# A change to a kernel

A Trainium2 kernel in raw Bass. Each change is traced through the code before it is run; then its result is given, and at the end why.

## The inputs

From the reference program:

~~~python
kernel_name = 'mk_seq_preln_d1_jaxref_r8_4b14d4'
_drawn_inputs = setup_inputs
def setup_inputs(seed: int=0):
    np.random.seed(seed)
    _w = jnp.asarray
    def _L0_attn_setup():
        import jax, jax.numpy as jnp
        import numpy as np
        HEADS = 16
        def _fm(t):
            return jax.nn.elu(t) + 1.0
        key = jax.random.key(seed)
        ks = jax.random.split(key, 9)
        B, N, D = (4, 1024, 128)
        s = 1.0 / np.sqrt(D)
        return {'x': jax.random.normal(ks[0], (B, N, D), dtype=jnp.float32), 'wq': jax.random.normal(ks[1], (D, D), dtype=jnp.float32) * s, 'bq': jnp.zeros((D,), dtype=jnp.float32), 'wk': jax.random.normal(ks[2], (D, D), dtype=jnp.float32) * s, 'bk': jnp.zeros((D,), dtype=jnp.float32), 'wv': jax.random.normal(ks[3], (D, D), dtype=jnp.float32) * s, 'bv': jnp.zeros((D,), dtype=jnp.float32), 'wo': jax.random.normal(ks[4], (D, D), dtype=jnp.float32) * s, 'bo': jnp.zeros((D,), dtype=jnp.float32)}
    _L0_attn_in = _L0_attn_setup()
    def _L0_ffn_setup():
        import jax, jax.numpy as jnp
        import numpy as np
        B, S, D, E, F = (2, 256, 128, 8, 512)
        key = jax.random.key(seed)
        ks = jax.random.split(key, 4)
        return {'hidden_states': jax.random.normal(ks[0], (B, S, D), dtype=jnp.float32), 'Wr': jax.random.normal(ks[1], (D, E), dtype=jnp.float32) * (1.0 / np.sqrt(D)), 'W1': jax.random.normal(ks[2], (E, D, F), dtype=jnp.float32) * (1.0 / np.sqrt(D)), 'b1': jnp.zeros((E, F), dtype=jnp.float32), 'W2': jax.random.normal(ks[3], (E, F, D), dtype=jnp.float32) * (1.0 / np.sqrt(F)), 'b2': jnp.zeros((E, D), dtype=jnp.float32)}
    _L0_ffn_in = _L0_ffn_setup()
    _d = {'L0_attn_x': _L0_attn_in['x'], 'L0_attn_wq': _L0_attn_in['wq'], 'L0_attn_bq': _L0_attn_in['bq'], 'L0_attn_wk': _L0_attn_in['wk'], 'L0_attn_bk': _L0_attn_in['bk'], 'L0_attn_wv': _L0_attn_in['wv'], 'L0_attn_bv': _L0_attn_in['bv'], 'L0_attn_wo': _L0_attn_in['wo'], 'L0_attn_bo': _L0_attn_in['bo'], 'L0_ffn_Wr': _L0_ffn_in['Wr'], 'L0_ffn_W1': _L0_ffn_in['W1'], 'L0_ffn_b1': _L0_ffn_in['b1'], 'L0_ffn_W2': _L0_ffn_in['W2'], 'L0_ffn_b2': _L0_ffn_in['b2']}
    _x0 = _d['L0_attn_x']
    _d['L0_attn_x'] = jax.random.normal(jax.random.fold_in(jax.random.key(seed), 1), (4, 512, 128), dtype=_x0.dtype)
    del _x0
    return _d
def setup_inputs(seed=0):
    import zlib
    import numpy as np
    out = dict(_drawn_inputs(seed))
    spreads = {'L0_attn_bq': (0.0, 2.0),
     'L0_attn_bk': (0.0, 2.0),
     'L0_attn_bv': (0.0, 0.1),
     'L0_attn_bo': (0.0, 0.1),
     'L0_ffn_b1': (0.0, 0.314),
     'L0_ffn_b2': (0.0, 0.1)}
    factors = {}
    for name, (base, spread) in spreads.items():
        noise = np.random.default_rng([zlib.crc32(name.encode()), seed]).standard_normal(out[name].shape)
        drawn = base * np.exp(spread * noise) if base else spread * noise
        out[name] = jnp.asarray(drawn.astype(out[name].dtype))
    for name, factor in factors.items():
        out[name] = (out[name] * factor).astype(out[name].dtype)
    return out
~~~

## The kernel

This version passes the check below. Parts that the changes do not touch are left out, as marked.

~~~python
from contextlib import ExitStack
import concourse.bass as bass
from concourse import mybir
F32 = mybir.dt.float32
F16 = mybir.dt.float16
BF16 = mybir.dt.bfloat16
I32 = mybir.dt.int32
U32 = mybir.dt.uint32
ALU = mybir.AluOpType
ACT = mybir.ActivationFunctionType
AX_X = mybir.AxisListType.X
P = 128
HEADS = 16
LN_EPS = 1e-5
DEN_EPS = 1e-6
WARM_START = 14
WARM_ROUTING = 36
def preln_linear_attention_moe(nc, x, wq, bq, wk, bk, wv, bv, wo, bo, Wr, W1, b1, W2, b2, out):
    B, N, D = x.shape
    E, _, F = W1.shape
    assert D == P and N % P == 0 and F % P == 0
    J = N // P
    T = B * J
    TOK = B * N
    HD = D // HEADS
    FC = F // P
    SLOT_TILES = T + E - 1
    RING = 4
    PROB, NUMBER = D, D + 1
    TAIL = D + 4
    ROW = D + TAIL
    REGION = TOK + P
    NV = D + 1
    CNT = 64
    ND = D + HEADS
    SKIP = 2 * TOK
    FAR = (E + 1) * REGION
    with ExitStack() as ctx:
        def sb(name, shape, dt=F32):
            return ctx.enter_context(nc.sbuf_tensor(name, shape, dt))
        def ps(name, shape, dt=F32):
            return ctx.enter_context(nc.psum_tensor(name, shape, dt))
        def sem(name):
            return ctx.enter_context(nc.semaphore(name))
        rows_dram = nc.dram_tensor("routed_rows", [(E + 1) * REGION, ROW], F32, kind="Internal").ap()
        x_sb = sb("x_sb", [P, T, D])
# ... lines 47 to 50 left out
        w1_sb = sb("w1_sb", [P, E, F])
        w2_sb = sb("w2_sb", [P, E, FC, D])
        b1_rows = sb("b1_rows", [E * FC, P])
        b1_sb = sb("b1_sb", [P, E * FC])
        b2_sb = sb("b2_sb", [P, E * D])
        bias_in = sb("bias_in", [P, 4 * D])
        bias_hi = sb("bias_hi", [P, 4 * D], BF16)
        bias_mid = sb("bias_mid", [P, 4 * D], BF16)
        bias_lo = sb("bias_lo", [P, 4 * D], BF16)
        bias_r1 = sb("bias_r1", [P, 4 * D])
        bias_r2 = sb("bias_r2", [P, 4 * D])
        bias_p0 = sb("bias_p0", [P, 4 * D], BF16)
        bias_p1 = sb("bias_p1", [P, 4 * D], BF16)
        bias_rows = sb("bias_rows", [P, 4 * D], BF16)
        ident = sb("ident", [P, P])
        head_mask = sb("head_mask", [P, D])
        head_sel = sb("head_sel", [P, HEADS])
        before = sb("before", [P, P], F16)
        ones16 = sb("ones16", [P, P], F16)
# ... lines 70 to 82 left out
        rs1 = sb("rs1", [P, T])
        nmr1 = sb("nmr1", [P, T])
        xn = sb("xn", [P, T, D])
# ... lines 86 to 111 left out
        rk_m = sb("rk_m", [P, T, E])
# ... lines 113 to 136 left out
        pair56 = ps("bank56", [P, 2, 512])
        bank = {i: ps(f"bank{i}", [P, 512]) for i in (0, 1, 4, 7)}
# ... lines 139 to 141 left out
        q_ps = bank[1]
        kv_ps = pair23[:].rearrange("p a (j c) -> p (a j) c", j=2)
        ks_ps = bank[4]
        hT_ps = bank[4]
        nd_ps = pair56[:].rearrange("p a (j c) -> p (a j) c", j=2)
        scT_ps = bank[7]
        lg_ps = bank[7]
        rk_ps = bank[7]
        b1_ps = bank[5]
        cnt_ps = bank[7]
        warm_ps = bank[0]
        tT_ps = [bank[0], bank[4]]
        hid_ps = [bank[2], bank[3]]
        y_ps = [bank[5], bank[6]]
        x_in = [sem(f"x_in{b}") for b in range(B)]
        wq_in, wkv_in, bias_in_s, wo_in, wr_in = sem("wq_in"), sem("wkv_in"), sem("bias_in_s"), sem("wo_in"), sem("wr_in")
        b1_in, b2_in, w1_in, w2_in = sem("b1_in"), sem("b2_in"), sem("w1_in"), sem("w2_in")
        pool_set, pool_const = sem("pool_set"), sem("pool_const")
        dve_const, bias_ch, bias_done = sem("dve_const"), sem("bias_ch"), sem("bias_done")
        st1_s, mv1_s, ve1_s, rs1_s, nmr1_s, xn_s = sem("st1_s"), sem("mv1_s"), sem("ve1_s"), sem("rs1_s"), sem("nmr1_s"), sem("xn_s")
        xnT_mm, xnT_s = sem("xnT_mm"), sem("xnT_s")
        q_mm, eq_s, q_s = sem("q_mm"), sem("eq_s"), sem("q_s")
        kv_mm, ek_s, k_s, v_s = sem("kv_mm"), sem("ek_s"), sem("k_s"), sem("v_s")
        ks_mm, kvd_s = sem("ks_mm"), sem("kvd_s")
        nd_mm, den_s, zed_s, sc_s = sem("nd_mm"), sem("den_s"), sem("zed_s"), sem("sc_s")
        scT_mm, scT_s = sem("scT_mm"), sem("scT_s")
# ... lines 168 to 170 left out
        lg_mm, lmax_s, lm_s, pick_s, first_s, onehot_s, total_s = (sem("lg_mm"), sem("lmax_s"), sem("lm_s"), sem("pick_s"),
                                                                  sem("first_s"), sem("onehot_s"), sem("total_s"))
        ex_s, exsum_s, prob_s = sem("ex_s"), sem("exsum_s"), sem("prob_s")
        rk_mm, rkm_s, rank_s, slot_s, number_s = sem("rk_mm"), sem("rkm_s"), sem("rank_s"), sem("slot_s"), sem("number_s")
# ... lines 175 to 184 left out
        x_v = x.rearrange("b (p j) d -> b p j d", j=J)
        out_flat = out.rearrange("b n d -> (b n) d")
        def tiles(b):
            return slice(b * J, (b + 1) * J)
        def tile_values(engine, table, i, n, top):
            cols = table[0:1, i:i + n] if isinstance(i, int) else table[0:1, bass.ds(i, n)]
            return nc.values_load_multi_w_load_instructions(
                cols, engines=[engine], min_val=0, max_val=top,
                skip_runtime_bounds_check_because="sums of counts of tokens and tiles, which the shapes bound")[1]
        def pad_experts(eng, engine, experts):
            eng.wait_ge(number_s, 2)
            eng.wait_ge(pad_at_s, 1)
            for at in tile_values(engine, pad_at, experts[0], len(experts), (E + 1) * REGION - P):
                eng.dma_start(rows_dram[bass.ds(at, P), :], pad_rows[:]).then_inc(pads_out, 16)
        @block.sync
        def _(sp):
            for b in range(B):
                sp.dma_start(x_sb[:, tiles(b), :], x_v[b]).then_inc(x_in[b], 16)
            sp.dma_start(wo_sb[:], wo).then_inc(wo_in, 16)
            sp.dma_start(wr_sb[:], Wr).then_inc(wr_in, 16)
            sp.dma_start(b1_rows[:], b1.rearrange("e (c p) -> (e c) p", p=P)).then_inc(b1_in, 16)
            for h in range(2):
                es = slice(h * E // 2, (h + 1) * E // 2)
                sp.dma_start(w1_sb[:, es, :], W1[es].rearrange("e d f -> d e f")).then_inc(w1_in, 16)
            for e in range(E):
                sp.dma_start(w2_sb[:, e], W2[e].rearrange("(c p) d -> p c d", p=P)).then_inc(w2_in, 16)
            sp.dma_start(b2_sb[:], b2.rearrange("e d -> (e d)").partition_broadcast(P)).then_inc(b2_in, 16)
            pad_experts(sp, mybir.EngineType.SP, range(E // 2))
            def first_rows(i, n):
                return tile_values(mybir.EngineType.SP, tile_start, i, n, (E + 1) * REGION - P)
            def load_h(at, r, transposed):
                if transposed is not None:
                    sp.wait_ge(tT_mm, transposed)
                sp.dma_start(slot_h[:, r, :], rows_dram[bass.ds(at, P), 0:D]).then_inc(slot_h_in[r], 16)
            def load_x(at, r, old):
                if old is not None:
                    sp.wait_ge(y_out[r], old)
                sp.dma_start(slot_x[:, r, :], rows_dram[bass.ds(at, P), D:ROW]).then_inc(slot_x_in[r], 16)
            sp.wait_ge(tile_start_s, 1)
            sp.wait_ge(rows_out, 16 * T)
            sp.wait_ge(pads_out, 16 * E)
            at = first_rows(0, RING)
            for i in range(RING):
                load_h(at[i], i, None)
            load_x(at[0], 0, None)
            ahead = first_rows(RING, RING - 1)
            for i in range(RING - 1):
                load_h(ahead[i], i, i + 1)
                load_x(at[i + 1], i + 1, None)
            loops = (SLOT_TILES - 2 * RING + 1) // RING
            with sp.Fori(0, loops) as m:
                at = first_rows(m * RING + RING, RING + 3)
                for r in range(RING):
                    load_h(at[r + 3], (r + 3) % RING, m * RING + r + RING)
                    load_x(at[r], r, m * 16 + 16)
            done = (loops + 1) * RING
            at = first_rows(done, SLOT_TILES - done)
            for i in range(done, SLOT_TILES):
                if i + 3 < SLOT_TILES:
                    load_h(at[i + 3 - done], (i + 3) % RING, i + 4 - RING)
                load_x(at[i - done], i % RING, i // RING * 16)
            for r in range(RING):
                sp.wait_ge(y_out[r], 16 * ((SLOT_TILES - r + RING - 1) // RING))
        @block.gpsimd
        def _(pool):
            n = [0]
            def cleared(ins):
                n[0] += 1
                ins.then_inc(pool_set, 1)
                pool.wait_ge(pool_set, n[0])
            def select(t, pattern, cm, op, fill, base=0):
                return pool.affine_select(out=t, in_=t, compare_op=op, fill=fill, base=base, pattern=pattern,
                                          channel_multiplier=cm)
            cleared(pool.memset(ident[:], 0.0))
            select(ident[:], [[-1, P]], 1, ALU.not_equal, 1.0).then_inc(pool_const, 1)
            pool.memset(minus_half[:], -0.5).then_inc(pool_const, 1)
            def ln_scale(b, mv_s, mv, ve_s, ve, nm, rs_s, rs):
                pool.wait_ge(mv_s, J * (b + 1))
                pool.tensor_scalar(ve[:, tiles(b)], mv[:, tiles(b), 1], LN_EPS, None, ALU.add).then_inc(ve_s, 1)
                pool.tensor_scalar(nm[:, tiles(b)], mv[:, tiles(b), 0], -1.0, None, ALU.mult).then_inc(ve_s, 1)
                pool.wait_ge(ve_s, 2 * (b + 1))
                pool.tensor_tensor(rs[:, tiles(b)], ve[:, tiles(b)], minus_half[:], ALU.pow).then_inc(rs_s, 1)
                pool.wait_ge(rs_s, b + 1)
            def ln1(b):
                ln_scale(b, mv1_s, mv1, ve1_s, ve1, nm1, rs1_s, rs1)
                pool.tensor_tensor(nmr1[:, tiles(b)], nm1[:, tiles(b)], rs1[:, tiles(b)], ALU.mult).then_inc(nmr1_s, 1)
            def ln2(b):
                if b == B - 1:
                    pool.wait_ge(ve2_s, 2 * (b + 1))
                    pool.tensor_tensor(rs2[:, tiles(b)], ve2[:, tiles(b)], minus_half[:], ALU.pow).then_inc(rs2_s, 1)
                    return
                ln_scale(b, mv2_s, mv2, ve2_s, ve2, nm2, rs2_s, rs2)
                for t in range(b * J, (b + 1) * J):
                    pool.tensor_scalar(rows[:, t, 0:D], rows[:, t, D:2 * D], nm2[:, t:t + 1], rs2[:, t:t + 1],
                                       ALU.add, ALU.mult).then_inc(h_s, 1)
            def scatter_rows(b):
                pool.wait_ge(slot_s, b + 1)
# ... lines 282 to 288 left out
            def scatter_output(i):
                r = i % RING
                pool.wait_ge(y_s, i + 1)
                pool.indirect_dma_start(
                    out=out_flat,
                    out_offset=bass.IndirectOffsetOnAxis(ap=slot_x[:, r, NUMBER:NUMBER + 1].bitcast(U32), axis=0),
                    in_=y_sb[:, r, :], in_offset=None, bounds_check=TOK - 1, oob_is_err=False)\
                    .then_inc(y_out[r], 16)
# ... lines 297 to 320 left out
            pool.iota(tile_thr[:], pattern=[[0, E], [P, T]], base=0, channel_multiplier=0,
                      allow_small_or_imprecise_dtypes=True).then_inc(pool_const, 1)
            pool.iota(tile_no[:], pattern=[[1, SLOT_TILES], [0, E]], base=0, channel_multiplier=0,
                      allow_small_or_imprecise_dtypes=True).then_inc(pool_const, 1)
            pool.wait_ge(number_s, 1)
            ln2(0)
# ... lines 327 to 332 left out
            scatter_rows(3)
            for i in range(SLOT_TILES):
                scatter_output(i)
        @block.scalar
        def _(act):
            act.dma_start(wq_sb[:], wq).then_inc(wq_in, 16)
            for i, bias in enumerate((bq, bk, bv, bo)):
                act.dma_start(bias_in[:, i * D:(i + 1) * D], bias.partition_broadcast(P)).then_inc(bias_in_s, 16)
            act.dma_start(wkv_sb[:, 0:D], wk).then_inc(wkv_in, 16)
            act.dma_start(wkv_sb[:, D:2 * D], wv).then_inc(wkv_in, 16)
            def normalise(b):
                act.wait_ge(x_in[b], 16)
                act.wait_ge(nmr1_s, b + 1)
                for t in range(b * J, (b + 1) * J):
                    act.activation(xn[:, t, :], x_sb[:, t, :], ACT.Identity, bias=nmr1[:, t:t + 1],
                                   scale=rs1[:, t:t + 1]).then_inc(xn_s, 1)
            def copy_xnT(b):
                act.wait_ge(xnT_mm, b + 1)
                act.copy(xnT[:, tiles(b), :], xnT_ps[:].rearrange("p (j d) -> p j d", j=J)).then_inc(xnT_s, 1)
            def exp_q(b):
                act.wait_ge(q_mm, b + 1)
                act.activation(e_q[:, b, :], q_ps[:], ACT.Exp, bias=-1.0).then_inc(eq_s, 1)
            def exp_k_copy_v(b):
                for h in range(2):
                    act.wait_ge(kv_mm, 2 * b + h + 1)
                    ts = slice(b * J + 2 * h, b * J + 2 * h + 2)
                    kv = kv_ps[:, 2 * h:2 * h + 2, :]
                    act.activation(e_k[:, ts, :], kv[:, :, 0:D], ACT.Exp, bias=-1.0).then_inc(ek_s, 1)
                    act.copy(v_sb[:, ts, 0:D], kv[:, :, D:2 * D]).then_inc(v_s, 1)
            def copy_scT(b):
                act.wait_ge(scT_mm, b + 1)
                act.copy(scT[:, tiles(b), :], scT_ps[:].rearrange("p (j d) -> p j d", j=J)).then_inc(scT_s, 1)
            def copy_hT(b):
                act.wait_ge(hT_mm, b + 1)
                act.copy(hT[:, tiles(b), :], hT_ps[:].rearrange("p (j d) -> p j d", j=J)).then_inc(hT_s, 1)
            def exp_logits(b):
                act.wait_ge(lm_s, b + 1)
                act.activation(ex[:, tiles(b), :], lm[:, tiles(b), :], ACT.Exp).then_inc(ex_s, 1)
            normalise(0)
            for s in range(B + 2):
                if s < B:
                    copy_xnT(s)
                    exp_q(s)
                    if s + 1 < B:
                        normalise(s + 1)
                if s >= 2:
                    copy_hT(s - 2)
                if s < B:
                    exp_k_copy_v(s)
                if 1 <= s <= B:
                    copy_scT(s - 1)
                if s >= 2:
                    exp_logits(s - 2)
            act.wait_ge(b1_mm, 1)
            act.copy(b1_sb[:], b1_ps[:, 0:E * FC]).then_inc(b1_s, 1)
            act.preload_act_table(ACT.Gelu)
            pad_experts(act, mybir.EngineType.Activation, range(E // 2, E))
            def copy_tT(i, r, k):
                act.wait_ge(tT_mm, i + 1)
                act.copy(tT[:, r, :], tT_ps[k][:, 0:P]).then_inc(tT_s, 1)
            def gelu(i, k):
                act.wait_ge(hid_mm, i + 1)
                act.wait_ge(b1st_s, i + 1)
                for c in range(FC):
                    act.activation(hid[:, k, c, :], hid_ps[k][:, c * P:(c + 1) * P], ACT.Gelu,
                                   bias=b1_st[:, k, c:c + 1]).then_inc(hid_s, 1)
            copy_tT(0, 0, 0)
            copy_tT(1, 1, 1)
# ... lines 401 to 413 left out
        def _(dve):
# ... lines 415 to 418 left out
            dve.memset(rows[:, :, 2 * D:ROW], 0.0).then_inc(dve_const, 1)
            dve.memset(pad_rows[:], 0.0).then_inc(dve_const, 1)
            def moments(t0, src, st_s, st, mv_s, mv):
                for t in range(t0, t0 + J):
                    dve.bn_stats(st[:, t, :], src[:, t, :]).then_inc(st_s, 1)
                for t in range(t0, t0 + J):
                    dve.wait_ge(st_s, t + 1)
                    dve.bn_aggr(mv[:, t, :], st[:, t, :]).then_inc(mv_s, 1)
            def moments1(b):
                dve.wait_ge(x_in[b], 16)
                moments(b * J, x_sb, st1_s, st1, mv1_s, mv1)
            def bias_parts():
                c = [0]
                def step(ins):
                    c[0] += 1
                    ins.then_inc(bias_ch, 1)
                    dve.wait_ge(bias_ch, c[0])
                dve.wait_ge(bias_in_s, 64)
                step(dve.tensor_scalar(bias_in[:, 0:2 * D], bias_in[:, 0:2 * D], 1.0, None, ALU.add))
                step(dve.tensor_copy(bias_hi[:], bias_in[:]))
                step(dve.tensor_tensor(bias_r1[:], bias_in[:], bias_hi[:], ALU.subtract))
                step(dve.tensor_copy(bias_mid[:], bias_r1[:]))
                step(dve.tensor_tensor(bias_r2[:], bias_r1[:], bias_mid[:], ALU.subtract))
                step(dve.tensor_copy(bias_lo[:], bias_r2[:]))
                dve.wait_ge(pool_const, 1)
                step(dve.tensor_scalar(bias_p0[:], bias_hi[:], ident[:, 0:1], None, ALU.mult))
                step(dve.scalar_tensor_tensor(out=bias_p1[:], in0=bias_mid[:], scalar=ident[:, 1:2], in1=bias_p0[:],
                                              op0=ALU.mult, op1=ALU.add))
                dve.scalar_tensor_tensor(out=bias_rows[:], in0=bias_lo[:], scalar=ident[:, 2:3], in1=bias_p1[:],
                                         op0=ALU.mult, op1=ALU.add).then_inc(bias_done, 1)
            def feature_q(b):
                dve.wait_ge(eq_s, b + 1)
                dve.scalar_tensor_tensor(out=qT[:, b, :], in0=e_q[:, b, :], scalar=1.0, in1=q_ps[:], op0=ALU.min,
                                         op1=ALU.max).then_inc(q_s, 1)
            def feature_k(b):
                for h in range(2):
                    ts = slice(b * J + 2 * h, b * J + 2 * h + 2)
                    kv = kv_ps[:, 2 * h:2 * h + 2, :]
                    dve.wait_ge(v_s, 2 * b + h + 1)
                    dve.scalar_tensor_tensor(out=k_sb[:, ts, :], in0=e_k[:, ts, :], scalar=1.0, in1=kv[:, :, 0:D],
                                             op0=ALU.min, op1=ALU.max).then_inc(k_s, 1)
            def head_blocks(b):
                dve.wait_ge(ks_mm, b + 1)
                if b == 0:
                    dve.wait_ge(pool_const, 3)
                dve.tensor_tensor(kvd[:, b, 0:D], ks_ps[:, 0:D], head_mask[:], ALU.mult).then_inc(kvd_s, 1)
                dve.tensor_scalar(kvd[:, b, D:ND], head_sel[:], ks_ps[:, D:NV], None, ALU.mult).then_inc(kvd_s, 1)
            def attend(b):
                dve.wait_ge(nd_mm, b + 1)
                dve.tensor_scalar(den[:, tiles(b), :], nd_ps[:, :, D:ND], DEN_EPS, None, ALU.add).then_inc(den_s, 1)
                dve.wait_ge(den_s, b + 1)
                dve.reciprocal(zed[:, tiles(b), :], den[:, tiles(b), :]).then_inc(zed_s, 1)
                dve.wait_ge(zed_s, b + 1)
                dve.tensor_tensor(sc[:, tiles(b), :].rearrange("p j (h e) -> p j h e", e=HD),
                                  nd_ps[:, :, 0:D].rearrange("p j (h e) -> p j h e", e=HD),
                                  zed[:, tiles(b), :].unsqueeze(3).broadcast_to([P, J, HEADS, HD]), ALU.mult)\
                    .then_inc(sc_s, 1)
            def residual(b):
                dve.wait_ge(att_mm, b + 1)
                dve.tensor_tensor(rows[:, tiles(b), D:2 * D], att_ps[:].rearrange("p (j d) -> p j d", j=J),
                                  x_sb[:, tiles(b), :], ALU.add).then_inc(x1_s, 1)
                dve.wait_ge(x1_s, b + 1)
                moments(b * J, rows[:, :, D:2 * D], st2_s, st2, mv2_s, mv2)
            def last_ln2(b):
                dve.wait_ge(mv2_s, J * (b + 1))
                dve.tensor_scalar(ve2[:, tiles(b)], mv2[:, tiles(b), 1], LN_EPS, None, ALU.add).then_inc(ve2_s, 1)
                dve.tensor_scalar(nm2[:, tiles(b)], mv2[:, tiles(b), 0], -1.0, None, ALU.mult).then_inc(ve2_s, 1)
                dve.wait_ge(ve2_s, 2 * (b + 1))
                dve.wait_ge(rs2_s, b + 1)
                for t in range(b * J, (b + 1) * J):
                    dve.tensor_scalar(rows[:, t, 0:D], rows[:, t, D:2 * D], nm2[:, t:t + 1], rs2[:, t:t + 1],
                                      ALU.add, ALU.mult).then_inc(h_s, 1)
            def route(b):
                ts = tiles(b)
                lg = lg_ps[:, 0:J * E].rearrange("p (j e) -> p j e", j=J)
                dve.wait_ge(lg_mm, b + 1)
                dve.tensor_reduce(lmax[:, ts], lg, AX_X, ALU.max).then_inc(lmax_s, 1)
                dve.wait_ge(lmax_s, b + 1)
                dve.tensor_tensor(lm[:, ts, :], lg, lmax[:, ts].unsqueeze(2).broadcast_to([P, J, E]), ALU.subtract)\
                    .then_inc(lm_s, 1)
                dve.wait_ge(lm_s, b + 1)
                if b == 0:
                    dve.wait_ge(pool_const, 5)
                dve.scalar_tensor_tensor(out=pick[:, ts, :], in0=lm[:, ts, :], scalar=0.0, in1=region[:],
                                         op0=ALU.is_equal, op1=ALU.mult).then_inc(pick_s, 1)
                dve.wait_ge(pick_s, b + 1)
                dve.tensor_reduce(first[:, ts], pick[:, ts, :], AX_X, ALU.max).then_inc(first_s, 1)
                dve.wait_ge(first_s, b + 1)
                dve.tensor_tensor(onehot[:, ts, :], region[:], first[:, ts].unsqueeze(2).broadcast_to([P, J, E]),
                                  ALU.is_equal).then_inc(onehot_s, 1)
                dve.wait_ge(onehot_s, b + 1)
                with nc.allow_low_precision(reason="counts up to the tiles of a batch"):
                    dve.tensor_reduce(total[:, b, :], onehot[:, ts, :].rearrange("p j e -> p e j"), AX_X, ALU.add)\
                        .then_inc(total_s, 1)
            def top_probability(b):
                dve.wait_ge(ex_s, b + 1)
                dve.tensor_reduce(exsum[:, tiles(b)], ex[:, tiles(b), :], AX_X, ALU.add).then_inc(exsum_s, 1)
                dve.wait_ge(exsum_s, b + 1)
                dve.reciprocal(rows[:, tiles(b), 2 * D], exsum[:, tiles(b)]).then_inc(prob_s, 1)
            def slots(b):
                ts = tiles(b)
                if b < B - 1:
                    dve.wait_ge(rk_mm, b + 1)
                dve.tensor_tensor(rk_m[:, ts, :], rk_ps[:, 0:J * E].rearrange("p (j e) -> p j e", j=J),
                                  onehot[:, ts, :], ALU.mult).then_inc(rkm_s, 1)
                dve.wait_ge(rkm_s, b + 1)
                dve.tensor_reduce(rank[:, ts], rk_m[:, ts, :], AX_X, ALU.add).then_inc(rank_s, 1)
                dve.wait_ge(rank_s, b + 1)
                dve.scalar_tensor_tensor(out=slot[:, ts], in0=first[:, ts], scalar=float(REGION), in1=rank[:, ts],
                                         op0=ALU.mult, op1=ALU.add).then_inc(slot_s, 1)
            moments1(0)
            bias_parts()
            for b in range(1, B):
                moments1(b)
            for s in range(B + 2):
                if 1 <= s <= B:
                    head_blocks(s - 1)
                if s < B:
                    feature_q(s)
                if 3 <= s <= B:
                    top_probability(s - 3)
                    slots(s - 3)
                if 1 <= s <= B:
                    attend(s - 1)
                if s < B:
                    feature_k(s)
                if s >= 2:
                    route(s - 2)
                if 1 <= s <= B:
                    residual(s - 1)
                if s == B:
                    top_probability(B - 2)
                    slots(B - 2)
                    last_ln2(B - 1)
            top_probability(B - 1)
            c = [0]
            def step(ins):
                c[0] += 1
                ins.then_inc(route_ch, 1)
                dve.wait_ge(route_ch, c[0])
            dve.wait_ge(pool_const, 9)
            dve.wait_ge(cnt_mm, 1)
            cnt = cnt_ps[0:1, CNT:CNT + E]
            dve.tensor_tensor(pad_at[:], cnt, region_row[:], ALU.add).then_inc(pad_at_s, 1)
            slots(B - 1)
            step(dve.tensor_tensor(over[:], cnt.unsqueeze(2).broadcast_to([1, E, T]), tile_thr[:], ALU.is_gt))
# ... lines 565 to 579 left out
            def experts_of(i, n):
                return tile_values(mybir.EngineType.DVE, tile_expert, i, n, E - 1)
            def stage_w1(e, k, old):
                if old is not None:
                    dve.wait_ge(hid_mm, old + 1)
                dve.tensor_copy(w1_st[:, k, :], w1_sb[:].rearrange("p e f -> p (e f)")[:, bass.ds(e * F, F)])\
                    .then_inc(w1_s, 1)
            def stage_w2(e, k, old):
                if old is not None:
                    dve.wait_ge(y_mm, old + 1)
                dve.tensor_copy(b1_st[:, k, :], b1_sb[:, bass.ds(e * FC, FC)]).then_inc(b1st_s, 1)
                dve.tensor_copy(w2_st[:, k].rearrange("p c d -> p (c d)"),
                                w2_sb[:].rearrange("p e c d -> p (e c d)")[:, bass.ds(e * F, F)]).then_inc(w2_s, 1)
            def output_rows(i, e, r, k, old):
                dve.wait_ge(y_mm, i + 1)
                if old is not None:
                    dve.wait_ge(y_out[r], old)
                dve.tensor_tensor(yb[:, r, :], y_ps[k][:, 0:D], b2_sb[:, bass.ds(e * D, D)], ALU.add).then_inc(yb_s, 1)
                dve.wait_ge(yb_s, i + 1)
                dve.scalar_tensor_tensor(out=y_sb[:, r, :], in0=yb[:, r, :], scalar=slot_x[:, r, PROB:PROB + 1],
                                         in1=slot_x[:, r, 0:D], op0=ALU.mult, op1=ALU.add).then_inc(y_s, 1)
# ... lines 601 to 635 left out
        def _(pe):
            def normalised_T(b):
                if b == 0:
                    pe.wait_ge(pool_const, 1)
                else:
                    pe.wait_ge(xnT_s, b)
                for j in range(J):
                    pe.wait_ge(xn_s, b * J + j + 1)
                    last = pe.transpose(xnT_ps[:, j * P:(j + 1) * P], xn[:, b * J + j, :], ident[:])
                last.then_inc(xnT_mm, 1)
            def product_ks(b):
                pe.wait_ge(k_s, 2 * (b + 1))
                pe.wait_ge(v_s, 2 * (b + 1))
                if b == 0:
                    pe.wait_ge(dve_const, 6)
                if b >= 2:
                    pe.wait_ge(hT_s, b - 1)
                for j in range(J):
                    t = b * J + j
                    last = pe.matmul(ks_ps[:, 0:NV], k_sb[:, t, :], v_sb[:, t, :], start=j == 0, stop=j == J - 1)
                last.then_inc(ks_mm, 1)
            def product_q(b):
                pe.wait_ge(xnT_s, b + 1)
                if b == 0:
                    pe.wait_ge(wq_in, 16)
                elif b >= 2:
                    pe.wait_ge(x1_s, b - 1)
                else:
                    pe.wait_ge(q_s, b)
                pe.matmul(q_ps[:], wq_sb[:], xnT[:, tiles(b), :].rearrange("p j d -> p (j d)"), start=True, stop=False)
                if b == 0:
                    pe.wait_ge(bias_done, 1)
                pe.matmul(q_ps[:], bias_rows[:, 0:D], ones_bf[:], start=False, stop=True).then_inc(q_mm, 1)
            def product_kv(b):
                if b == 0:
                    pe.wait_ge(wkv_in, 32)
                else:
                    pe.wait_ge(k_s, 2 * b)
                    pe.wait_ge(v_s, 2 * b)
                for j in range(J):
                    dst = kv_ps[:, j, :]
                    pe.matmul(dst, xnT[:, b * J + j, :], wkv_sb[:], start=True, stop=False)
                    last = pe.matmul(dst, ones_bf[:, 0:P], bias_rows[:, D:3 * D], start=False, stop=True)
                    if j % 2:
                        last.then_inc(kv_mm, 1)
            def product_nd(b):
                pe.wait_ge(q_s, b + 1)
                pe.wait_ge(kvd_s, 2 * (b + 1))
                if b >= 1:
                    pe.wait_ge(sc_s, b)
                for j in range(J):
                    last = pe.matmul(nd_ps[:, j, 0:ND], qT[:, b, j * P:(j + 1) * P],
                                     kvd[:, b, :], start=True, stop=True)
                last.then_inc(nd_mm, 1)
            def scores_T(b):
                if b >= 2:
                    pe.wait_ge(rkm_s, b - 1)
                pe.wait_ge(sc_s, b + 1)
                for j in range(J):
                    last = pe.transpose(scT_ps[:, j * P:(j + 1) * P], sc[:, b * J + j, :], ident[:])
                last.then_inc(scT_mm, 1)
            def rows_T(b):
                pe.wait_ge(kvd_s, 2 * min(b + 2, B))
                for j in range(J):
                    pe.wait_ge(h_s, b * J + j + 1)
                    last = pe.transpose(hT_ps[:, j * P:(j + 1) * P], rows[:, b * J + j, 0:D], ident[:])
                last.then_inc(hT_mm, 1)
            def product_o(b):
                pe.wait_ge(scT_s, b + 1)
                pe.wait_ge(q_s, min(b + 2, B))
                if b == 0:
                    pe.wait_ge(wo_in, 16)
                for j in range(J):
                    dst = att_ps[:, j * D:(j + 1) * D]
                    pe.matmul(dst, scT[:, b * J + j, :], wo_sb[:], start=True, stop=False)
                    last = pe.matmul(dst, ones_bf[:, 0:P], bias_rows[:, 3 * D:4 * D], start=False, stop=True)
                last.then_inc(att_mm, 1)
            def logits(b):
                pe.wait_ge(hT_s, b + 1)
                pe.wait_ge(scT_s, min(b + 2, B))
                if b == B - 1:
                    pe.wait_ge(rkm_s, b)
                if b == 0:
                    pe.wait_ge(wr_in, 16)
                for j in range(J):
                    last = pe.matmul(lg_ps[:, j * E:(j + 1) * E], hT[:, b * J + j, :], wr_sb[:], start=True, stop=True)
                last.then_inc(lg_mm, 1)
            def rank_sums(b):
                if b == 0:
                    pe.wait_ge(pool_const, 4)
                pe.wait_ge(onehot_s, b + 1)
                pe.wait_ge(total_s, b + 1)
                t0 = b * J
                rk = rk_ps[:, 0:J * E]
                pe.matmul(rk, before[:], onehot[:, tiles(b), :].rearrange("p j e -> p (j e)"), start=True, stop=False)
                for a in range(b):
                    pe.matmul(rk.rearrange("p (j e) -> p j e", e=E), ones16[:],
                              total[:, a:a + 1, :].broadcast_to([P, J, E]), start=False, stop=False)
                for j in range(J - 1):
                    last = pe.matmul(rk[:, (j + 1) * E:].rearrange("p (j e) -> p j e", e=E), ones16[:],
                                     onehot[:, t0 + j:t0 + j + 1, :].broadcast_to([P, J - 1 - j, E]), start=False,
                                     stop=j == J - 2)
                if b < B - 1:
                    last.then_inc(rk_mm, 1)
                    return
                for a in range(B):
                    last = pe.matmul(cnt_ps[:, CNT:CNT + E], ones16[:], total[:, a, :], start=a == 0, stop=a == B - 1)
                last.then_inc(cnt_mm, 1)
            def keep_warm(n):
                for _ in range(n):
                    pe.matmul(warm_ps[:], ones_bf[:, 0:P], ones_bf[:], start=True, stop=True)
            pe.wait_ge(dve_const, 1)
            keep_warm(WARM_START)
            for s in range(B + 2):
                if s < B:
                    normalised_T(s)
                if 1 <= s <= B:
                    product_ks(s - 1)
                if 3 <= s <= B:
                    rank_sums(s - 3)
                if s < B:
                    product_q(s)
                if 1 <= s <= B:
                    product_nd(s - 1)
                if s >= 2:
                    rows_T(s - 2)
                if s < B:
                    product_kv(s)
                if 1 <= s <= B:
                    scores_T(s - 1)
                if s >= 2:
                    logits(s - 2)
                if 1 <= s <= B:
                    product_o(s - 1)
                if s == B:
                    rank_sums(B - 2)
            pe.wait_ge(b1_in, 16)
            pe.wait_ge(sc_s, B)
            pe.transpose(b1_ps[:, 0:E * FC], b1_rows[:], ident[0:E * FC, 0:E * FC]).then_inc(b1_mm, 1)
            rank_sums(B - 1)
            keep_warm(WARM_ROUTING)
            def slots_T(i, r, k, turn):
                if not (isinstance(i, int) and i < 2):
                    pe.wait_ge(tT_s, i - 1)
                pe.wait_ge(slot_h_in[r], turn * 16)
                pe.transpose(tT_ps[k][:, 0:P], slot_h[:, r, :], ident[:]).then_inc(tT_mm, 1)
            def hidden(i, r, k):
                pe.wait_ge(tT_s, i + 1)
# ... lines 784 to 790 left out
            def down(i, k):
                pe.wait_ge(hid_s, (i + 1) * FC)
                pe.wait_ge(w2_s, i + 1)
                if not (isinstance(i, int) and i < 2):
                    pe.wait_ge(yb_s, i - 1)
                for c in range(FC):
                    last = pe.matmul(y_ps[k][:, 0:D], hid[:, k, c, :], w2_st[:, k, c, :], start=c == 0, stop=c == FC - 1)
                last.then_inc(y_mm, 1)
# ... lines 799 to 819 left out
_INS = ['L0_attn_x', 'L0_attn_wq', 'L0_attn_bq', 'L0_attn_wk', 'L0_attn_bk', 'L0_attn_wv', 'L0_attn_bv', 'L0_attn_wo',
        'L0_attn_bo', 'L0_ffn_Wr', 'L0_ffn_W1', 'L0_ffn_b1', 'L0_ffn_W2', 'L0_ffn_b2']
def kernel(**inputs):
# ... lines 823 to 828 left out
    for name in _INS:
        a = _np.ascontiguousarray(inputs[name])
        arrays[f"in_{name}_dram"] = a
        args.append(nc.dram_tensor(f"in_{name}_dram", a.shape, _mybir.dt.from_np(a.dtype), kind="ExternalInput").ap())
    shape = inputs['L0_attn_x'].shape
    args.append(nc.dram_tensor("out_0_dram", shape, _mybir.dt.float32, kind="ExternalOutput").ap())
# ... lines 835 to 838 left out
~~~

## The check

Each version is built for the chip and then run in the instruction-level simulator with its race detector on. The run must end, and the outputs must be finite and agree with the reference within bounds. A version can fail by a data race, a semaphore race, a deadlock, NaN or inf, wrong values, a read of memory that it has not written, or a refusal by the build. The simulator fills memory that was never written with NaN and refuses most reads of bytes that still belong to an earlier tile.

## Change 1, to the kernel above

~~~diff
--- before.py
+++ after.py
@@ -15,6 +15,9 @@
 DEN_EPS = 1e-6
 WARM_START = 14
 WARM_ROUTING = 36
+WARM_FIRST = 4
+WARM_LAST = (4, 24, 3)
+VEC = 2
 def preln_linear_attention_moe(nc, x, wq, bq, wk, bk, wv, bv, wo, bo, Wr, W1, b1, W2, b2, out):
     B, N, D = x.shape
     E, _, F = W1.shape
@@ -31,8 +34,9 @@
     ROW = D + TAIL
     REGION = TOK + P
     NV = D + 1
-    CNT = 64
     ND = D + HEADS
+    LG = ND + 16
+    CNT = LG + J * E
     SKIP = 2 * TOK
     FAR = (E + 1) * REGION
     with ExitStack() as ctx:
@@ -54,13 +58,12 @@
         b1_sb = sb("b1_sb", [P, E * FC])
         b2_sb = sb("b2_sb", [P, E * D])
         bias_in = sb("bias_in", [P, 4 * D])
+        bias_b = sb("bias_b", [P, 4 * D])
         bias_hi = sb("bias_hi", [P, 4 * D], BF16)
+        bias_rest = sb("bias_rest", [P, 4 * D])
         bias_mid = sb("bias_mid", [P, 4 * D], BF16)
-        bias_lo = sb("bias_lo", [P, 4 * D], BF16)
-        bias_r1 = sb("bias_r1", [P, 4 * D])
-        bias_r2 = sb("bias_r2", [P, 4 * D])
-        bias_p0 = sb("bias_p0", [P, 4 * D], BF16)
-        bias_p1 = sb("bias_p1", [P, 4 * D], BF16)
+        part_mask = sb("part_mask", [P, 1])
+        part_step = sb("part_step", [P, 2])
         bias_rows = sb("bias_rows", [P, 4 * D], BF16)
         ident = sb("ident", [P, P])
         head_mask = sb("head_mask", [P, D])
@@ -145,11 +148,11 @@
         hT_ps = bank[4]
         nd_ps = pair56[:].rearrange("p a (j c) -> p (a j) c", j=2)
         scT_ps = bank[7]
-        lg_ps = bank[7]
-        rk_ps = bank[7]
+        lg_ps = bank[5][:, LG:LG + J * E]
+        rk_ps = bank[6][:, LG:LG + J * E]
         b1_ps = bank[5]
-        cnt_ps = bank[7]
-        warm_ps = bank[0]
+        cnt_ps = bank[6]
+        warm_ps = bank[7]
         tT_ps = [bank[0], bank[4]]
         hid_ps = [bank[2], bank[3]]
         y_ps = [bank[5], bank[6]]
@@ -157,7 +160,7 @@
         wq_in, wkv_in, bias_in_s, wo_in, wr_in = sem("wq_in"), sem("wkv_in"), sem("bias_in_s"), sem("wo_in"), sem("wr_in")
         b1_in, b2_in, w1_in, w2_in = sem("b1_in"), sem("b2_in"), sem("w1_in"), sem("w2_in")
         pool_set, pool_const = sem("pool_set"), sem("pool_const")
-        dve_const, bias_ch, bias_done = sem("dve_const"), sem("bias_ch"), sem("bias_done")
+        masks_s, xnv_s, dve_const, bias_ch, bias_done = sem("masks_s"), sem("xnv_s"), sem("dve_const"), sem("bias_ch"), sem("bias_done")
         st1_s, mv1_s, ve1_s, rs1_s, nmr1_s, xn_s = sem("st1_s"), sem("mv1_s"), sem("ve1_s"), sem("rs1_s"), sem("nmr1_s"), sem("xn_s")
         xnT_mm, xnT_s = sem("xnT_mm"), sem("xnT_s")
         q_mm, eq_s, q_s = sem("q_mm"), sem("eq_s"), sem("q_s")
@@ -198,7 +201,11 @@
                 eng.dma_start(rows_dram[bass.ds(at, P), :], pad_rows[:]).then_inc(pads_out, 16)
         @block.sync
         def _(sp):
-            for b in range(B):
+            sp.dma_start(x_sb[:, tiles(0), :], x_v[0]).then_inc(x_in[0], 16)
+            sp.dma_start(x_sb[:, tiles(1), :], x_v[1]).then_inc(x_in[1], 16)
+            for i, bias in enumerate((bq, bk, bv, bo)):
+                sp.dma_start(bias_in[:, i * D:(i + 1) * D], bias.partition_broadcast(P)).then_inc(bias_in_s, 16)
+            for b in range(2, B):
                 sp.dma_start(x_sb[:, tiles(b), :], x_v[b]).then_inc(x_in[b], 16)
             sp.dma_start(wo_sb[:], wo).then_inc(wo_in, 16)
             sp.dma_start(wr_sb[:], Wr).then_inc(wr_in, 16)
@@ -258,6 +265,10 @@
             cleared(pool.memset(ident[:], 0.0))
             select(ident[:], [[-1, P]], 1, ALU.not_equal, 1.0).then_inc(pool_const, 1)
             pool.memset(minus_half[:], -0.5).then_inc(pool_const, 1)
+            cleared(pool.memset(part_mask[:], 1.0))
+            select(part_mask[:], [[0, 1]], -1, ALU.is_ge, 0.0, base=2).then_inc(masks_s, 1)
+            cleared(pool.memset(part_step[:], -1.0))
+            select(part_step[:], [[-1, 2]], 1, ALU.is_ge, 0.0, base=-1).then_inc(masks_s, 1)
             def ln_scale(b, mv_s, mv, ve_s, ve, nm, rs_s, rs):
                 pool.wait_ge(mv_s, J * (b + 1))
                 pool.tensor_scalar(ve[:, tiles(b)], mv[:, tiles(b), 1], LN_EPS, None, ALU.add).then_inc(ve_s, 1)
@@ -336,14 +347,13 @@
         @block.scalar
         def _(act):
             act.dma_start(wq_sb[:], wq).then_inc(wq_in, 16)
-            for i, bias in enumerate((bq, bk, bv, bo)):
-                act.dma_start(bias_in[:, i * D:(i + 1) * D], bias.partition_broadcast(P)).then_inc(bias_in_s, 16)
             act.dma_start(wkv_sb[:, 0:D], wk).then_inc(wkv_in, 16)
             act.dma_start(wkv_sb[:, D:2 * D], wv).then_inc(wkv_in, 16)
+            act.preload_act_table(ACT.Exp)
             def normalise(b):
                 act.wait_ge(x_in[b], 16)
                 act.wait_ge(nmr1_s, b + 1)
-                for t in range(b * J, (b + 1) * J):
+                for t in range(b * J, (b + 1) * J - (VEC if b == 0 else 0)):
                     act.activation(xn[:, t, :], x_sb[:, t, :], ACT.Identity, bias=nmr1[:, t:t + 1],
                                    scale=rs1[:, t:t + 1]).then_inc(xn_s, 1)
             def copy_xnT(b):
@@ -372,17 +382,20 @@
             for s in range(B + 2):
                 if s < B:
                     copy_xnT(s)
-                    exp_q(s)
                     if s + 1 < B:
                         normalise(s + 1)
-                if s >= 2:
-                    copy_hT(s - 2)
+                if 3 <= s <= B:
+                    exp_logits(s - 3)
                 if s < B:
+                    exp_q(s)
                     exp_k_copy_v(s)
                 if 1 <= s <= B:
                     copy_scT(s - 1)
                 if s >= 2:
+                    copy_hT(s - 2)
+                if s == B:
                     exp_logits(s - 2)
+            exp_logits(B - 1)
             act.wait_ge(b1_mm, 1)
             act.copy(b1_sb[:], b1_ps[:, 0:E * FC]).then_inc(b1_s, 1)
             act.preload_act_table(ACT.Gelu)
@@ -434,18 +447,17 @@
                     ins.then_inc(bias_ch, 1)
                     dve.wait_ge(bias_ch, c[0])
                 dve.wait_ge(bias_in_s, 64)
-                step(dve.tensor_scalar(bias_in[:, 0:2 * D], bias_in[:, 0:2 * D], 1.0, None, ALU.add))
-                step(dve.tensor_copy(bias_hi[:], bias_in[:]))
-                step(dve.tensor_tensor(bias_r1[:], bias_in[:], bias_hi[:], ALU.subtract))
-                step(dve.tensor_copy(bias_mid[:], bias_r1[:]))
-                step(dve.tensor_tensor(bias_r2[:], bias_r1[:], bias_mid[:], ALU.subtract))
-                step(dve.tensor_copy(bias_lo[:], bias_r2[:]))
-                dve.wait_ge(pool_const, 1)
-                step(dve.tensor_scalar(bias_p0[:], bias_hi[:], ident[:, 0:1], None, ALU.mult))
-                step(dve.scalar_tensor_tensor(out=bias_p1[:], in0=bias_mid[:], scalar=ident[:, 1:2], in1=bias_p0[:],
-                                              op0=ALU.mult, op1=ALU.add))
-                dve.scalar_tensor_tensor(out=bias_rows[:], in0=bias_lo[:], scalar=ident[:, 2:3], in1=bias_p1[:],
-                                         op0=ALU.mult, op1=ALU.add).then_inc(bias_done, 1)
+                dve.wait_ge(masks_s, 2)
+                dve.tensor_scalar(bias_b[:, 2 * D:], bias_in[:, 2 * D:], part_mask[:], None, ALU.mult)\
+                    .then_inc(bias_ch, 1)
+                c[0] += 1
+                step(dve.tensor_scalar(bias_b[:, 0:2 * D], bias_in[:, 0:2 * D], 1.0, part_mask[:], ALU.add, ALU.mult))
+                step(dve.tensor_copy(bias_hi[:], bias_b[:]))
+                step(dve.scalar_tensor_tensor(out=bias_rest[:], in0=bias_hi[:], scalar=part_step[:, 0:1],
+                                              in1=bias_b[:], op0=ALU.mult, op1=ALU.add))
+                step(dve.tensor_copy(bias_mid[:], bias_rest[:]))
+                dve.scalar_tensor_tensor(out=bias_rows[:], in0=bias_mid[:], scalar=part_step[:, 1:2],
+                                         in1=bias_rest[:], op0=ALU.mult, op1=ALU.add).then_inc(bias_done, 1)
             def feature_q(b):
                 dve.wait_ge(eq_s, b + 1)
                 dve.scalar_tensor_tensor(out=qT[:, b, :], in0=e_q[:, b, :], scalar=1.0, in1=q_ps[:], op0=ALU.min,
@@ -479,10 +491,11 @@
                                   x_sb[:, tiles(b), :], ALU.add).then_inc(x1_s, 1)
                 dve.wait_ge(x1_s, b + 1)
                 moments(b * J, rows[:, :, D:2 * D], st2_s, st2, mv2_s, mv2)
-            def last_ln2(b):
+            def last_scales(b):
                 dve.wait_ge(mv2_s, J * (b + 1))
                 dve.tensor_scalar(ve2[:, tiles(b)], mv2[:, tiles(b), 1], LN_EPS, None, ALU.add).then_inc(ve2_s, 1)
                 dve.tensor_scalar(nm2[:, tiles(b)], mv2[:, tiles(b), 0], -1.0, None, ALU.mult).then_inc(ve2_s, 1)
+            def last_rows(b):
                 dve.wait_ge(ve2_s, 2 * (b + 1))
                 dve.wait_ge(rs2_s, b + 1)
                 for t in range(b * J, (b + 1) * J):
@@ -490,7 +503,7 @@
                                       ALU.add, ALU.mult).then_inc(h_s, 1)
             def route(b):
                 ts = tiles(b)
-                lg = lg_ps[:, 0:J * E].rearrange("p (j e) -> p j e", j=J)
+                lg = lg_ps.rearrange("p (j e) -> p j e", j=J)
                 dve.wait_ge(lg_mm, b + 1)
                 dve.tensor_reduce(lmax[:, ts], lg, AX_X, ALU.max).then_inc(lmax_s, 1)
                 dve.wait_ge(lmax_s, b + 1)
@@ -519,7 +532,7 @@
                 ts = tiles(b)
                 if b < B - 1:
                     dve.wait_ge(rk_mm, b + 1)
-                dve.tensor_tensor(rk_m[:, ts, :], rk_ps[:, 0:J * E].rearrange("p (j e) -> p j e", j=J),
+                dve.tensor_tensor(rk_m[:, ts, :], rk_ps.rearrange("p (j e) -> p j e", j=J),
                                   onehot[:, ts, :], ALU.mult).then_inc(rkm_s, 1)
                 dve.wait_ge(rkm_s, b + 1)
                 dve.tensor_reduce(rank[:, ts], rk_m[:, ts, :], AX_X, ALU.add).then_inc(rank_s, 1)
@@ -527,29 +540,39 @@
                 dve.scalar_tensor_tensor(out=slot[:, ts], in0=first[:, ts], scalar=float(REGION), in1=rank[:, ts],
                                          op0=ALU.mult, op1=ALU.add).then_inc(slot_s, 1)
             moments1(0)
+            moments1(1)
+            dve.wait_ge(nmr1_s, 1)
+            for t in range(J - VEC, J):
+                dve.tensor_scalar(xn[:, t, :], x_sb[:, t, :], rs1[:, t:t + 1], nmr1[:, t:t + 1], ALU.mult, ALU.add)\
+                    .then_inc(xnv_s, 1)
             bias_parts()
-            for b in range(1, B):
+            for b in range(2, B):
                 moments1(b)
             for s in range(B + 2):
                 if 1 <= s <= B:
                     head_blocks(s - 1)
                 if s < B:
                     feature_q(s)
-                if 3 <= s <= B:
+                if s == B:
                     top_probability(s - 3)
                     slots(s - 3)
                 if 1 <= s <= B:
                     attend(s - 1)
                 if s < B:
                     feature_k(s)
-                if s >= 2:
-                    route(s - 2)
+                if 3 <= s < B:
+                    top_probability(s - 3)
+                    slots(s - 3)
                 if 1 <= s <= B:
                     residual(s - 1)
                 if s == B:
+                    last_scales(B - 1)
+                if s >= 2:
+                    route(s - 2)
+                if s == B:
+                    last_rows(B - 1)
                     top_probability(B - 2)
                     slots(B - 2)
-                    last_ln2(B - 1)
             top_probability(B - 1)
             c = [0]
             def step(ins):
@@ -640,7 +663,12 @@
                 else:
                     pe.wait_ge(xnT_s, b)
                 for j in range(J):
-                    pe.wait_ge(xn_s, b * J + j + 1)
+                    if b:
+                        pe.wait_ge(xn_s, b * J + j + 1 - VEC)
+                    elif j < J - VEC:
+                        pe.wait_ge(xn_s, j + 1)
+                    else:
+                        pe.wait_ge(xnv_s, j + 1 - (J - VEC))
                     last = pe.transpose(xnT_ps[:, j * P:(j + 1) * P], xn[:, b * J + j, :], ident[:])
                 last.then_inc(xnT_mm, 1)
             def product_ks(b):
@@ -688,9 +716,9 @@
                                      kvd[:, b, :], start=True, stop=True)
                 last.then_inc(nd_mm, 1)
             def scores_T(b):
-                if b >= 2:
-                    pe.wait_ge(rkm_s, b - 1)
                 pe.wait_ge(sc_s, b + 1)
+                if b >= 1:
+                    pe.wait_ge(scT_s, b)
                 for j in range(J):
                     last = pe.transpose(scT_ps[:, j * P:(j + 1) * P], sc[:, b * J + j, :], ident[:])
                 last.then_inc(scT_mm, 1)
@@ -712,9 +740,8 @@
                 last.then_inc(att_mm, 1)
             def logits(b):
                 pe.wait_ge(hT_s, b + 1)
-                pe.wait_ge(scT_s, min(b + 2, B))
-                if b == B - 1:
-                    pe.wait_ge(rkm_s, b)
+                if b >= 1:
+                    pe.wait_ge(lm_s, b)
                 if b == 0:
                     pe.wait_ge(wr_in, 16)
                 for j in range(J):
@@ -724,9 +751,11 @@
                 if b == 0:
                     pe.wait_ge(pool_const, 4)
                 pe.wait_ge(onehot_s, b + 1)
+                if b >= 1:
+                    pe.wait_ge(rkm_s, b)
                 pe.wait_ge(total_s, b + 1)
                 t0 = b * J
-                rk = rk_ps[:, 0:J * E]
+                rk = rk_ps
                 pe.matmul(rk, before[:], onehot[:, tiles(b), :].rearrange("p j e -> p (j e)"), start=True, stop=False)
                 for a in range(b):
                     pe.matmul(rk.rearrange("p (j e) -> p j e", e=E), ones16[:],
@@ -749,26 +778,35 @@
             for s in range(B + 2):
                 if s < B:
                     normalised_T(s)
+                if s == 0:
+                    keep_warm(WARM_FIRST)
                 if 1 <= s <= B:
                     product_ks(s - 1)
-                if 3 <= s <= B:
-                    rank_sums(s - 3)
                 if s < B:
                     product_q(s)
+                if s == B:
+                    rank_sums(s - 3)
                 if 1 <= s <= B:
                     product_nd(s - 1)
-                if s >= 2:
-                    rows_T(s - 2)
                 if s < B:
                     product_kv(s)
+                if 3 <= s < B:
+                    rank_sums(s - 3)
+                if s == B:
+                    keep_warm(WARM_LAST[0])
                 if 1 <= s <= B:
                     scores_T(s - 1)
                 if s >= 2:
-                    logits(s - 2)
+                    rows_T(s - 2)
                 if 1 <= s <= B:
                     product_o(s - 1)
+                if s == B + 1:
+                    keep_warm(WARM_LAST[2])
+                if s >= 2:
+                    logits(s - 2)
                 if s == B:
                     rank_sums(B - 2)
+                    keep_warm(WARM_LAST[1])
             pe.wait_ge(b1_in, 16)
             pe.wait_ge(sc_s, B)
             pe.transpose(b1_ps[:, 0:E * FC], b1_rows[:], ident[0:E * FC, 0:E * FC]).then_inc(b1_mm, 1)
~~~

### Trace

1. Hunks in order:
 - Constants: `WARM_FIRST`, `WARM_LAST`, `VEC` are added. With J=4, E=8 and ND=144, `LG`=160 and `CNT`=192.
 - SBUF: `bias_b`, `bias_rest`, `part_mask` and `part_step` replace five bias buffers.
 - PSUM: `lg_ps` is bank 5 columns 160:192, `rk_ps` bank 6 columns 160:192, `cnt_ps` bank 6 columns 192:200, `warm_ps` bank 7.
 - Semaphores `masks_s` and `xnv_s` are added.
 - SP takes the bias loads; Pool builds the two masks.
 - ACT drops its bias loads, preloads Exp, normalises two tiles fewer in batch 0, and reorders its stages.
 - DVE has a new bias split, `last_scales`/`last_rows`, two normalised tiles, and a new stage order.
 - PE has new waits in `normalised_T`, `scores_T`, `logits` and `rank_sums`, more warm matmuls, and a new stage order.

2. Masks. `part_mask` keeps 1 where 2-p>=0, so p=0..2. `part_step` keeps -1 where p-1-c>=0: column 0 from p=1, column 1 from p=2. Row 0 of `bias_rest` is b, rows 1 and 2 are b-hi. `bias_rows` becomes bf16(b), bf16(b-hi), and bf16(b-hi-mid). Rows from 3 on are zero. The sum of three parts is the same split as before.

3. Bias counts. The first op raises `bias_ch` to 1 with c=1, and the next step waits for 2, so both halves of `bias_b` are done before `bias_hi`. `masks_s` 2 covers both selects. Four loads make `bias_in_s` 64, and the wait is for the full total. SBUF use shrinks. Pointer scalars are [P,1] fp32, which is legal.

4. Split normalisation. ACT does t=0,1 and DVE t=2,3 of batch 0. PE waits `xn_s` 1, 2 and then `xnv_s` 1, 2. Batch 1, j=0 waits 4+0+1-2=3; batch 3, j=3 waits 14, which is ACT's total 2+12. DVE waits `nmr1_s` 1, and Pool issues that product only after `rs_s` 1, so both scalars have landed.

5. Does the warm target overwrite `scT_ps` in bank 7? At s=4, `keep_warm(4)` precedes `scores_T(3)`, but `product_o(2)` waited `scT_s` 3. The 24 matmuls come after `product_o(3)`, which waited `scT_s` 4. At s=0 nothing else uses bank 7. `scores_T(b)` waits `scT_s` b. No overlap in bank 7.

6. Deadlock, s=3. PE runs T(3), ks(2) needing `hT_s` 1, q(3) needing `x1_s` 2, nd(2), kv(3), rank_sums(0), scores_T(2), rows_T(1), o(2), logits(1) needing `lm_s` 1. ACT runs copy_xnT(3), exp_logits(0) needing `lm_s` 1 from DVE's s=2, exp_q(3), k/v, copy_scT(2), copy_hT(1). DVE's slots(0) needs `rk_mm` 1, which only needs `onehot_s` and `total_s` from s=2. Progress is possible.

7. Deadlock, s=4. rank_sums(1) needs `onehot_s` 2 and `rkm_s` 1, both from s=3. DVE top_probability(1) needs `ex_s` 2, given by exp_logits(1) early in ACT's s=4. route(2) needs `lg_mm` 3, hence `hT_s` 3, and exp_logits(2) follows copy_hT(2). At s=5, logits(3) needs `lm_s` 3 and `hT_s` 4, the latter from `last_rows(3)`. That needs `rs2_s` 4 from Pool, fed by `last_scales(3)`. No cycle is visible; Pool's middle is left out.

8. `ve2_s` has two incrementers. Can DVE's `last_scales(3)` meet Pool's wait for 6? It follows `residual(3)`, which waits `att_mm` 4. `product_o(3)` follows rows_T(2), which waited `h_s` 12, so Pool's ln2(2) is past its wait. The new PE order of rows_T before product_o secures this.

9. Bytes and bits in banks 5 and 6. `nd_ps` uses columns 0:144 and 256:400 of each, so 160:200 is free. nd matmuls use `start=True` and clear the bank's bits, but each nd and lg product is one matmul, and each rk group is issued without interruption before the cnt group. The values stay right.

10. Banks rather than bytes. The Trainium skill's PSUM page says a TensorE write and a VectorE access in one bank and quadrant at once collide even at disjoint columns, so the guard must be per bank. Is rank_sums(0) at s=3 ordered with attend(2)'s reads of bank 6? PE after nd(2) meets only kv(3), waiting `k_s` 6 and `v_s` 6 (feature_k(2), DVE s=2), then `pool_const` 4, `onehot_s` 1 and `total_s` 1, all from before attend(2). `sc_s` 3 is first waited for in scores_T(2), afterwards. So `pe.matmul(rk, ...)` into bank 6 is not ordered with `nd_ps[:, :, 0:D]` being read there. Before the change rk was in bank 7.

11. s=4. rank_sums(1) raises `rk_mm` 2 and DVE slots(1) reads `rk_ps` in bank 6. The next PE work is nd(3), which waits `q_s` 4, `kvd_s` 8 and `sc_s` 3. DVE met all of these before slots(1): head_blocks(3) and feature_q came first where they apply. Nothing waits `rkm_s` 2 before nd j=2 writes bank 6. This is a second unordered pair, and the two are started by neighbouring events.

12. Tail. After logits(3) writes bank 5, PE waits `b1_in` 16 and `sc_s` 4, both old, then transposes into `b1_ps`, bank 5. DVE route(3) reads `lg_ps` in bank 5 on `lg_mm` 4. No wait orders them. ACT's b1 copy is safe, since exp_logits(3) waits `lm_s` 4 first.

13. Other bank uses. logits(b) at bank 5 follows scores_T(b+1), which waited `sc_s` b+2, for b up to 2. nd(2) waits `kvd_s` 6, after route(0). rank_sums(2) waits `rkm_s` 2 and follows `sc_s` 4. rank_sums(3) waits `rkm_s` 3. These are ordered.

14. Does the printed code keep bank order elsewhere? `feature_k` waits `v_s`, not just `ek_s`, although it reads only k columns; that keeps ACT and DVE apart in one bank. The three pairs of steps 10 to 12 have no such wait.

15. Weighing. Arithmetic, byte ranges, counts and progress hold. The faults are same-bank accesses by PE and DVE with no ordering: first rank_sums(0) against attend(2), then nd(3) against slots(1), then the b1 transpose against route(3). The missing order is certain; overlap in time is not, and a checker that compares only bytes would let them by. A PSUM bank conflict is the forecast.

Verdict before the run: it fails with a data race (chance of passing: 36 in 100).

### Result

The version failed with a data race.

~~~text
PsumBankConflict: PSUM bank conflict (core 0): DVE READ(bank56) and the earlier PE WRITE(bank56) both use PSUM bank 3, partitions 0-31, and nothing orders them: the earlier instruction is PE instruction #134 and engine DVE is only synchronized with PE instructions through #122.
Prior Instruction I-1695 :  PE Matmult out=[dt.float32@bank56_set+696:[[1024, 128], [1, 8]]] in=[dt.float16@onehot_set+16:[[128, 128], [1, 8]], dt.float16@ones16_set:[[128, 128], [1, 128]]] start_tensor_calc=False stop_tensor_calc=True tile_size=(128, 128) tile_position=(0, 0)  update:S[rk_mm]++1
Current Instruction I-922 : DVE TensorScalarPtr wait:S[nd_mm]>=3 out=[dt.float32@den_set+128:[[256, 128], [1, 64]]] in=[dt.float32@bank56_set+128:[[1024, 128], [256, 4], [1, 16]], 0.000001] op0=AluOpType.add reverse0=False op1=AluOpType.bypass reverse1=False apply_transpose=False is_tensor_scalar_addr=False is_scalar_tensor_tensor=False is_tensor_tensor_scan=False negate_second_output=False  update:S[den_s]++1
~~~

## Trying a fix

Step 10 found this pair: the matmul that raises `rk_mm`, at column 184 of bank 6, is `rank_sums(0)`; the `TensorScalarPtr` waiting for `nd_mm` 3 is `attend(2)`. PE needs `sc_s` 3 first. Steps 11 and 12 name two like gaps, closed by `rkm_s` and `lm_s`.

~~~diff
--- before.py
+++ after.py
@@ -708,4 +708,6 @@
                         last.then_inc(kv_mm, 1)
             def product_nd(b):
+                if b == B - 1:
+                    pe.wait_ge(rkm_s, B - 2)
                 pe.wait_ge(q_s, b + 1)
                 pe.wait_ge(kvd_s, 2 * (b + 1))
@@ -751,4 +753,5 @@
                 if b == 0:
                     pe.wait_ge(pool_const, 4)
+                    pe.wait_ge(sc_s, 3)
                 pe.wait_ge(onehot_s, b + 1)
                 if b >= 1:
@@ -809,4 +812,5 @@
                     keep_warm(WARM_LAST[1])
             pe.wait_ge(b1_in, 16)
+            pe.wait_ge(lm_s, B)
             pe.wait_ge(sc_s, B)
             pe.transpose(b1_ps[:, 0:E * FC], b1_rows[:], ident[0:E * FC, 0:E * FC]).then_inc(b1_mm, 1)
~~~

Each wait makes PE's next write to bank 5 or 6 follow DVE's last read there. None closes a cycle on the printed lines: `attend(2)` needs only `nd(2)`, `slots(1)` needs `rank_sums(1)`, which precedes `nd(3)`, and `route(3)` needs `logits(3)`. The main risk is Pool's left-out order: scattering batch 2 before `ln2(3)` would deadlock, since `slots(2)` now follows `last_rows(3)`. Passing is likelier than not. Chance of passing: 77 in 100.

The patched version passed the check.

The run confirms that the three waits together clear the reported conflict and that Pool's unprinted order, a guess in the forecast, does not deadlock; no hunk was run alone, nor was the patched version run on a chip. It cures the fault with the bank layout kept, giving up `rank_sums(0)` beside `attend(2)` and all of `nd(3)` beside the read of `rk_ps` in `slots(1)`, though only j=2,3 use bank 6. "needs only `nd(2)`" is false: DVE first needs `eq_s` 4, which ACT raises after `q(3)`; PE issues `q(3)` before the new wait, so no cycle follows.

## Why change 1 failed

The deciding rule is the one the Trainium skill's PSUM page gives: two engines on one bank and quadrant must be ordered, whatever the columns. The page says an actual overlap raises an error and corrupts reads, so a run on a chip can give wrong results; that is not run.

Before the change the logits, ranks and counts lay in bank 7, away from `nd_ps` and `b1_ps`, so `sc_s` alone was enough to guard banks 5 and 6 at these lines.

The trace in hindsight. The forecast of a failure was right, and step 10 decided it; it quotes the read of `nd_ps[:, :, 0:D]`, while the message reports the earlier read of `nd_ps[:, :, D:ND]` in the same call. Step 6 is false in "which only needs `onehot_s` and `total_s`": rank_sums(0) also waits `pool_const` 4, as step 10 lists; progress is unaffected. Step 10's bracket "(feature_k(2), DVE s=2)" holds for `k_s` 6 alone: `v_s` 6 comes from ACT's `exp_k_copy_v(2)`, which is also before attend(2), so its conclusion holds. Step 8 is false in "The new PE order of rows_T before product_o secures this": rows_T(2) already preceded product_o(3) in the old order. The result settles step 15's doubt: the checker compares banks, not only bytes. The pairs of steps 11 and 12 follow from the printed waits, but no run reported either; the patched version orders both. Step 7 left Pool's unprinted middle open; the patched version's run ended, so that part makes no deadlock there.

To carry over. When a PSUM result moves into a bank that already has a user, check that any two accesses by different engines to one 32-partition quadrant of that bank are ordered, by a wait or a chain of waits; disjoint columns do not replace that order.
